# A change to a kernel

A Trainium2 kernel in raw Bass. Each change is traced through the code before it is run; then its result is given, and at the end why.

## The kernel

This version passes the check below. Parts that the changes do not touch are left out, as marked.

~~~python
from contextlib import ExitStack
import concourse.bass as bass
from concourse import mybir
F32 = mybir.dt.float32
BF16 = mybir.dt.bfloat16
ALU = mybir.AluOpType
ACT = mybir.ActivationFunctionType
AX = mybir.AxisListType
P = 128
EPS_RMS = 1e-6
EPS_LN = 1e-5
MASKED = -1e30
def layered_block_kernel(nc, x, attn_norm_w, ffn_norm_w, Wq, Wk, Wv, Wo, Wg, Wu, Wd, m_norm_w, Win, conv_w,
                         conv_b, Wx, A_log, Dp, Wout, gate_W, ln_scale, ln_bias, W1, b1, W2, b2, out):
    B, T, D = x.shape
    HF = D // P
    NC = T // P
    NH, HD = 16, D // 16
    NKV = Wk.shape[2] // HD
    NL = Win.shape[0]
    NS = A_log.shape[2]
    KC = conv_w.shape[2]
# ... lines 23 to 28 stand in the diff
    SCALE = float(HD) ** -0.5
    PRODUCTS = [(0, 0), (0, 1), (1, 0), (1, 1), (0, 2), (2, 0)]
    KR = len(PRODUCTS) * HD
    Q = P // 4
    NG = NS // 4
    NBK = D // Q
    ctx = ExitStack()
    with ctx:
        def sb(name, shape, dt=F32):
            return ctx.enter_context(nc.sbuf_tensor(name, shape, dt))
        sems = []
        def sem(name):
            s = ctx.enter_context(nc.semaphore(name))
            sems.append(s)
            return s
        win = sb("win", [P, NL, HF, 2 * D])
        wxd = sb("wxd", [P, NL, HF, D + 2 * NS])
        dpd = sb("dpd", [P, HF, P])
        wout = sb("wout", [P, NL, HF, D])
        wq = sb("wq", [P, HF, D])
        wk = sb("wk", [P, HF, P])
        wv = sb("wv", [P, HF, NKV * HD])
        wo = sb("wo", [P, NKV // 2, D])
        wg = sb("wg", [P, HF, FF])
        wu = sb("wu", [P, HF, FF])
        wd = sb("wd", [P, FT, D])
        w1 = sb("w1", [P, HF, NE * EH])
        w2 = sb("w2", [P, ET, D])
        b2r = sb("b2r", [NE, D])
# ... lines 58 to 62 left out
        b1c = sb("b1c", [P, ET])
        ident = sb("ident", [P, P])
        identb = sb("identb", [P, P], BF16)
        mean_w = sb("mean_w", [P, P])
        sum4 = sb("sum4", [P, Q])
        maskk = sb("maskk", [P, P], BF16)
        sele = sb("sele", [NE, NE * EH], BF16)
        rank_w = sb("rank_w", [P, NC, NE])
        epsc = sb("epsc", [P, 3])
        delta_pad = sb("delta_pad", [P, HF, KC - 1 + T])
        delta = delta_pad[:, :, KC - 1:KC - 1 + T]
        drep = [sb(f"drep{k}", [P, 4, T]) for k in range(2)]
        urep = [sb(f"urep{k}", [P, 4, T]) for k in range(2)]
        sz = [sb(f"sz{k}", [P, HF, T]) for k in range(2)]
# ... lines 77 to 83 stand in the diff
        crow = [sb(f"crow{k}", [P, T]) for k in range(2)]
        resid = [sb(f"resid{k}", [P, HF, T]) for k in range(3)]
        lg = sb("lg", [P, NC, NE])
        lmx = sb("lmx", [P, NC, 1])
        oh = sb("oh", [P, NC, NE])
        hxn = sb("hxn", [P, HF, T])
        x0h = hxn
        tB = hxn
        hrs = sb("hrs", [P, T])
        parts = sb("parts", [P, 3, HF + 1, T], BF16)
        partsf = parts[:].rearrange("p a h t -> p (a h t)").bitcast(F32)
        of = partsf[:, 0:NKV * T].rearrange("p (g t) -> p g t", g=NKV)
        hA = partsf[:, 0:HF * T].rearrange("p (h t) -> p h t", h=HF)
        xio = partsf[:, 0:NC * D].rearrange("p (c d) -> p c d", c=NC)
        oht = partsf[0:NE, HF * T:HF * T + T]
        ohtb = partsf[:, (HF + 1) * T:(HF + 2) * T].bitcast(BF16)[0:NE, 0:T]
        qst = sb("qst", [P, NH, T], BF16)
        kst = sb("kst", [P, NKV, T], BF16)
        vp = sb("vp", [P, NC, NKV, 2 * HD])
# ... lines 103 to 107 left out
        fin = prob[:, 0:NC * D]
        lns = prob[:, 0:HF * NE].rearrange("p (h e) -> p h e", h=HF)
        lnb = prob[:, HF * NE:2 * HF * NE].rearrange("p (h e) -> p h e", h=HF)
        norms = prob[:, 2 * HF * NE:2 * HF * NE + (NL + 2) * HF].rearrange("p (l h) -> p l h", h=HF)
        anw = norms[:, NL, :]
        fnw = norms[:, NL + 1, :]
        mnw = norms[:, 0:NL, :]
        mx = partsf[:, NKV * T:NKV * T + NC * NH].rearrange("p (c h) -> p c h", c=NC)
        negm = parts[0:NH, 0, 0, :]
        qk_dram = nc.dram_tensor("qk_parts", [3, (HF + 1) * P, T], BF16).ap()
        x0_dram = nc.dram_tensor("x_by_feature", [B, P, HF * T], F32).ap()
        nm_dram = nc.dram_tensor("neg_max", [NH, T], BF16).ap()
        bc_dram = nc.dram_tensor("bc_rows", [B * NL, 2 * NS, T], F32).ap()
        du_dram = nc.dram_tensor("delta_input", [2, 2, HF, P, T], F32).ap()
        gb = prob[:, 0:FT * T].rearrange("p (m t) -> p m t", t=T)
# ... lines 123 to 135 stand in the diff
        s_pool0 = sem("s_pool0")
        loads = [
            (win[:], Win.rearrange("l (h p) n -> p l h n", p=P)),
            (wxd[:], Wx.rearrange("l (h p) n -> p l h n", p=P)),
            (wout[:], Wout.rearrange("l (h p) n -> p l h n", p=P)),
            (wq[:], Wq[0].rearrange("(h p) n -> p h n", p=P)),
            (wk[:, :, 0:P // 2], Wk[0].rearrange("(h p) n -> p h n", p=P)),
            (wk[:, :, P // 2:P], Wk[0].rearrange("(h p) n -> p h n", p=P)),
            (wv[:], Wv[0].rearrange("(h p) n -> p h n", p=P)),
# ... lines 145 to 151 stand in the diff
            (fnw, half(ffn_norm_w[0])),
            (b1c[:], b1.rearrange("(m a) h -> (a h) m", a=P // EH)),
        ]
        for h in range(HF):
            rows = slice(h * P, h * P + P)
            loads += [
                (w1[:, h, :].rearrange("p (e n) -> p e n", e=NE), W1[:, rows, :].rearrange("e p n -> p e n")),
                (gwt[:, h, :], gate_W[:, rows].rearrange("e p -> p e")),
                (lns[:, h, :], ln_scale[:, rows].rearrange("e p -> p e")),
                (lnb[:, h, :], ln_bias[:, rows].rearrange("e p -> p e")),
                (mnw[:, :, h], m_norm_w[:, rows].rearrange("l p -> p l")),
                (cw[:, :, h, :], conv_w[:, rows, :].rearrange("l p k -> p l k")),
                (cb[:, :, h], conv_b[:, rows].rearrange("l p -> p l")),
                (dp[:, :, h], Dp[:, rows].rearrange("l p -> p l")),
            ]
        for l in range(NL):
            for n in range(4):
                loads.append((aneg[n * Q:(n + 1) * Q, l].rearrange("p g b -> p g b"),
                              A_log[l].rearrange("(b d) (g n) -> n d g b", d=Q, n=4)[n]))
        for j in range(4):
            for e in range(2):
                row = 32 * j + e * HD
                loads.append((wo[row:row + HD], Wo[0].rearrange("(b e j i) n -> e j i b n", e=2, j=4, i=HD)[e, j]))
# ... lines 175 to 180 stand in the diff
            @block.gpsimd
            def _(pool):
                count = [0]
                def link(ins):
                    count[0] += 1
                    ins.then_inc(s_pool0, 1)
                    pool.wait_ge(s_pool0, count[0])
                def select(t, fill, cond, base, pattern, row):
                    link(pool.affine_select(out=t, in_=t, compare_op=cond, fill=fill, base=base,
                                            pattern=pattern, channel_multiplier=row))
                for t in (ident, identb, maskk, sele):
                    link(pool.memset(t[:], 0.0))
                select(ident[:], 1.0, ALU.not_equal, 0, [[-1, P]], 1)
                select(identb[:], 1.0, ALU.not_equal, 0, [[-1, P]], 1)
                select(maskk[:], MASKED, ALU.is_ge, 0, [[1, P]], -1)
                select(sele[:].rearrange("e (a n) -> e a n", a=NE), 1.0, ALU.not_equal, 0,
                       [[-1, NE], [0, EH]], 1)
                link(pool.memset(mean_w[:], 1.0 / D))
            @block.scalar
            def _(act):
                act.wait_ge(s_load, 16 * len(loads))
                act.activation(aneg[:], aneg[:], ACT.Exp).then_inc(s_ae, 1)
            @block.tensor
            def _(pe):
                pe.wait_ge(s_load, 16 * len(loads))
                for m in range(ET):
                    for h in range(HF):
                        last = pe.matmul(mb[:, m * NE:(m + 1) * NE], w1[:, h, m * P:(m + 1) * P],
                                         lnb[:, h, :], start=(h == 0), stop=(h == HF - 1))
                last.then_inc(s_b1, 1)
            @block.vector
            def _(dve):
                count = [0]
                def link(ins):
# ... lines 215 to 220 stand in the diff
                    dve.memset(rank_w[:, :, e], float(NE - e))
                dve.memset(dk[:, :, 0:1], 0.0)
                dve.memset(delta_pad[:, :, 0:KC - 1], 0.0)
                dve.memset(vp[:], 1.0)
                dve.memset(qst[KR:P].bitcast(F32), 0.0)
                link(dve.memset(kst[KR:P].bitcast(F32), 0.0))
                dve.memset(kst[KR:KR + 1, :, :], 1.0)
                dve.wait_ge(s_pool0, 6)
                for e in range(2):
                    dve.tensor_reduce(side[:, e:e + 1], ident[:].rearrange("p (j e i) -> p e j i", e=2, i=HD)[:, e],
                                      AX.XY, ALU.add)
                dve.tensor_reduce(sum4[:], ident[:].rearrange("p (j i) -> p i j", i=Q), AX.X, ALU.add)
                dve.wait_ge(s_load, 16 * len(loads))
                for h in range(HF):
                    for w, c in ((wq, anw), (wk, anw), (wv, anw), (wg, fnw), (wu, fnw)):
                        link(dve.tensor_scalar(w[:, h, :], w[:, h, :], c[:, h:h + 1], None, ALU.mult))
                    for l in range(NL):
                        link(dve.tensor_scalar(win[:, l, h, :], win[:, l, h, :], mnw[:, l, h:h + 1], None,
                                               ALU.mult))
                dve.wait_ge(s_ae, 1)
                dve.tensor_scalar(aneg[:], aneg[:], -1.0, None, ALU.mult)
                dve.wait_ge(s_b1, 1)
                for m in range(ET):
                    for a in range(P // EH):
                        rows = slice(a * EH, (a + 1) * EH)
                        e = m * (P // EH) + a
                        dve.tensor_tensor(b1c[rows, m:m + 1], b1c[rows, m:m + 1],
                                          mb[rows, m * NE + e:m * NE + e + 1], ALU.add)
                for h in range(HF):
                    for e in range(NE):
                        dve.tensor_scalar(w1[:, h, e * EH:(e + 1) * EH], w1[:, h, e * EH:(e + 1) * EH],
                                          lns[:, h, e:e + 1], None, ALU.mult)
# ... lines 253 to 264 left out
        m_bc = sem("m_bc")
        m_row = sem("m_row")
        m_kept = sem("m_kept")
# ... lines 268 to 343 left out
        h_st = sem("h_st")
        h_p = sem("h_p")
        h_pv = sem("h_pv")
        h_dl = sem("h_dl")
        h_ri = sem("h_ri")
        h_ot = sem("h_ot")
        h_rw = sem("h_rw")
        h_on = sem("h_on")
        h_wo = sem("h_wo")
        h_r2 = sem("h_r2")
        h_g = sem("h_g")
        h_gc = sem("h_gc")
        h_si = sem("h_si")
        h_u = sem("h_u")
        h_h = sem("h_h")
        h_wd = sem("h_wd")
        MAXB = [[(0, 0), (P, 2)], [(0, 3)], [(0, 1)]]
        EXPB = [[[0], [1], [2], [3]], [[0], [1], [2], [3]], [[0, 1], [2, 3]], [[0, 1, 2, 3]]]
        EXPN = [len(b) for b in EXPB]
        NB = 3
        EXPT = sum(EXPN) * NKV
        def exp_unit(s):
            return sum(EXPN) * (s // NC) + sum(EXPN[0:s % NC])
        def phase_of(q):
            t, pos = divmod(q, 3)
            i, l = ((t, 0), (t - 1, 2), (t, 1))[pos]
            return (i, l) if 0 <= i < B else None
        PHASES = [phase_of(q) for q in range(3 * (B + 1))]
        RANK = {il: e for e, il in enumerate(il for il in PHASES if il is not None)}
        OWN = (4, 7, 12, 15)
        def made(u, own):
            e, n = divmod(u, NS)
            k = e * len(OWN) + sum(1 for j in OWN if j < n)
            return k if own else u - k
        def unit_at(slot):
            q, n = divmod(slot, NS)
# ... lines 380 to 382 left out
            return e, PHASES[q][1], n, NS * e + n
        def tiles_of(n):
            return n // 8, n % 8 // 2, 2 * (n % 2)
        PTS = 2 * NS
        TURN = 3 * PTS
        ATTEND = [(s, part) for s in range(NH) for part in range(2 if s % NC < 2 else 1)]
        HEAD = ([("load",), ("centre",), ("var",), ("scale",), ("norm",)]
# ... lines 390 to 393 left out
                + [("gate", m) for m in range(FT)] + [("silu",)] + [("up", m) for m in range(FT)]
                + [("down", m) for m in range(FT)])
# ... lines 396 to 412 left out
        assert all(len(v) == len(HEAD) and list(v) == sorted(v) for v in PLACE.values())
        CHAIN = [("dve", 0, "gated"), ("pe", 0, "out", 0), ("dve", 1, "added", 0), ("pe", 1, "out", 1), ("dve", 3, "added", 1)]
        BEGIN = [("act", 3, "square"), ("pe", 3, "stat"), ("act", 5, "root"), ("dve", 6, "norm"), ("pe", 7, "xb", 0),
# ... lines 416 to 418 left out
                 ("dve", 15, "conv", 1), ("pe", 16, "rows"), ("act", 16, "row"), ("pe", 17, "dl", 0),
# ... lines 420 to 424 left out
        EXPERT = [("sp", 0, "x0"), ("pe", 2, "mean"), ("dve", 3, "x1"), ("pe", 3, "logits"), ("pe", 4, "var"),
                  ("dve", 5, "centre"), ("act", 5, "square"), ("dve", 7, "pick"), ("pe", 7, "turn"),
# ... lines 427 to 439 left out
        def steps_of(engine):
# ... lines 441 to 457 left out
            for (name, *rest), p in zip(HEAD, PLACE.get(engine, ())):
                at[p % TURN].append(("head", 1 - p // TURN, name, tuple(rest)))
            if engine == "sp":
                at[2 * PTS + 12].append(("head", 2, "fetch", ()))
            return at
        UNITS = {"b": -12, "drive": -1, "decay": -5, "scan": -4, "c": -7, "weigh": 3, "sum": 0}
        def run(engine, units, ends, durings, begins, experts, heads):
            at = steps_of(engine)
            tables = {"end": ends, "during": durings, "begin": begins, "expert": experts, "head": heads}
# ... lines 467 to 469 left out
                        slot, half = divmod(t * TURN + p - UNITS[name], 2)
                        if (now := unit_at(slot)) is not None:
                            units[name](*now, half)
                    for kind, off, name, which in at[p]:
                        if 0 <= t + off < B and name in tables[kind]:
                            tables[kind][name](t + off, *which)
        def sp_program(sp):
            def rows_of(e, first, n):
                g = tiles_of(n)[1]
                return bc_dram[e, first + 4 * g:first + 4 * g + 4, :].rearrange(
                    "n (o t) -> n o t", o=1).broadcast_to([4, Q, T])
            def u_rows_b(e, l, n, u, half):
                if half or n % 2:
# ... lines 483 to 489 stand in the diff
                        sp.wait_ge(u_made, made(2 * (c - 1), True))
                sp.dma_start(brow[c % 2][:], rows_of(e, 0, n)
                             ).then_inc(b_in[c % 2], 16)
            def u_rows_c(e, l, n, u, half):
                if half or n % 2:
                    return
                c = u // 2
                if c >= 2:
                    sp.wait_ge(u_weighed, 2 * (c - 1))
                sp.dma_start(crow[c % 2][:], rows_of(e, NS, n)
                             ).then_inc(c_in[c % 2], 16)
            def m_put(i, l, k, h):
                e = RANK[i, l]
# ... lines 503 to 505 left out
            def m_spread(i, l, k, h):
                e = RANK[i, l]
                sp.wait_ge((d_out, u_out)[k][h], 16 * (e + 1))
                if e > 0:
                    last = NS * (e - 1) + 8 * (h + 1)
                    if k == 0:
                        sp.wait_ge(u_decay, HF * last)
                    else:
                        sp.wait_ge(u_driven, made(last, False))
                        if made(last, True):
                            sp.wait_ge(u_made, made(last, True))
                for j in range(4):
                    sp.dma_start((drep, urep)[k][h][j * Q:(j + 1) * Q], du_dram[e % 2, k, h].rearrange(
                        "(b p) t -> p b t", p=Q)).then_inc((d_in, u_in)[k][h], 16)
# ... lines 520 to 526 stand in the diff
                    sp.wait_ge(e_hp, ET * i)
                sp.dma_start(hxn[:].rearrange("p h t -> p (h t)"),
                             x0_dram[i:i + 1].rearrange("b p t -> (b p) t")).then_inc(e_x0, 16)
            def x_store(i):
                sp.wait_ge(e_fc, 2 * (i + 1))
                sp.dma_start(out[i:i + 1].rearrange("b (c p) d -> p (b c) d", p=P),
                             fin.rearrange("p (c d) -> p c d", c=NC)).then_inc(e_store, 16)
            def h_fetch(j):
                if j > 0:
                    sp.wait_ge(h_wo, HF * j)
                sp.dma_start(xio, x[j:j + 1].rearrange("b (c p) d -> p (b c) d", p=P)).then_inc(h_x, 16)
            def h_load(j):
                sp.wait_ge(h_x0, j + 1)
                sp.dma_start(x0_dram[j:j + 1].rearrange("b p t -> (b p) t"),
                             x0h[:].rearrange("p h t -> p (h t)")).then_inc(h_x0w, 16)
            def h_values(j):
# ... lines 543 to 547 left out
                for n, (kpart, qpart) in enumerate(PRODUCTS):
                    rows = slice(n * HD, (n + 1) * HD)
                    sp.dma_start(qst[rows], qk_dram[qpart, 0:D].rearrange("(h j) t -> j h t", j=HD)
                                 ).then_inc(h_qks, 16)
                    sp.dma_start(kst[rows], qk_dram[kpart, D:D + NKV * HD].rearrange(
                        "(h j) t -> j h t", j=HD)).then_inc(h_qks, 16)
            def h_maxrow(j):
# ... lines 555 to 557 left out
                sp.dma_start(qst[KR:KR + 1].rearrange("o h t -> o (h t)"),
# ... lines 559 to 563 left out
        def pe_program(pe):
            def project(dst, w, src, cols, n=P):
                for h in range(HF):
                    last = pe.matmul(dst, w[:, h, cols:cols + n], src[:, h, :], start=(h == 0), stop=(h == HF - 1))
                return last
# ... lines 569 to 572 left out
            def u_sum(e, l, n, u, half):
# ... lines 574 to 576 left out
                if n == 1:
# ... lines 578 to 581 left out
                    for h in range(HF):
                        last = pe.matmul(yb[:, h, :], dpd[:, h, :], xc[:, h, :], start=True, stop=False)
# ... lines 584 to 589 left out
            def m_out_(i, l, j):
# ... lines 591 to 596 left out
                project(mb[:], wout[:, l], sz[e % 2], j * P).then_inc(m_out, 1)
            def m_stat_(i, l):
# ... lines 599 to 602 left out
                stat(mb[:], mA).then_inc(m_stat, 1)
            def m_xb_(i, l, j):
                e = RANK[i, l]
                pe.wait_ge(m_xn, e + 1)
                if j > 0:
                    pe.wait_ge(m_xbp, HF * e + j)
                project(mb[:], win[:, l], xn, j * P).then_inc(m_xb, 1)
            def m_z_(i, l, j):
                e = RANK[i, l]
                if j == 0:
                    pe.wait_ge(m_xbp, HF * (e + 1))
                else:
                    pe.wait_ge(m_zc, HF * e + j)
                project(mb[:], win[:, l], xn, (HF + j) * P).then_inc(m_z, 1)
# ... lines 617 to 623 stand in the diff
                    pe.wait_ge(m_row, e + 1)
                else:
                    pe.wait_ge(m_delta, HF * e + j)
                project(mb[:], wxd[:, l], xc, j * P).then_inc(m_dl, 1)
            def x_mean(i):
                pe.wait_ge(e_x1, i + 1)
                pe.wait_ge(h_r2, (HF + 1) * min(i + 3, B))
                pe.wait_ge(h_h, FT * min(i + 3, B))
                stat(hb[:, 0, :], resid[i % 3]).then_inc(e_mean, 1)
            def x_logits(i):
                pe.wait_ge(e_cen, i + 1)
                for c in range(NC):
                    for h in range(HF):
                        last = pe.matmul(hb[:, 2, c * NE:(c + 1) * NE], tB[:, h, c * P:(c + 1) * P],
# ... lines 638 to 642 left out
            def x_turn(i):
                pe.wait_ge(e_oh, i + 1)
                for c in range(NC):
                    last = pe.transpose(hb[0:NE, 2, c * P:(c + 1) * P], oh[:, c, :], ident[:])
                last.then_inc(e_oht, 1)
            def x_up(i, m):
# ... lines 649 to 653 left out
                project(hb[:, m % 2, :], w1, tB, m * P).then_inc(e_hp, 1)
# ... lines 655 to 664 left out
            def x_back(i):
                pe.wait_ge(e_fin, i + 1)
                for b, bank in enumerate((2, 0)):
                    for c in range(2):
                        for h in range(HF):
                            last = pe.transpose(hb[:, bank, c * D + h * P:c * D + h * P + P],
                                                eA[:, h, (2 * b + c) * P:(2 * b + c + 1) * P], ident[:])
                    last.then_inc(e_ft, 1)
            def h_load(j):
# ... lines 674 to 678 left out
                for h in range(HF):
                    for c in range(NC):
# ... lines 681 to 685 left out
            def h_norm(j, m, bank):
                pe.wait_ge(h_sq, 2 * j + m)
                stat(hb[:, bank, :], hxn).then_inc(h_stat, 1)
            def h_qk(j, part):
                pe.wait_ge(h_xn, 2 * j + 1)
                if part < HF:
                    project(hb[:, part, :], wq, hxn, part * P)
                else:
                    project(hb[:, 2, :], wk, hxn, 0).then_inc(h_q, 1)
            def h_values(j):
                pe.wait_ge(h_lo2, j + 1)
                for c in range(NC):
                    for h in range(HF):
                        last = pe.matmul(hb[:, 0, c * 64:(c + 1) * 64], hxn[:, h, c * P:(c + 1) * P],
                                         wv[:, h, :], start=(h == 0), stop=(h == HF - 1))
                last.then_inc(h_v, 1)
            def h_max(j, h):
# ... lines 703 to 705 left out
                for b in range(NB):
                    if h > 0:
                        pe.wait_ge(h_mx, NB * (NH * j + h - 1) + b + 1)
                    for col, c in MAXB[b]:
                        n = (c + 1) * P
                        pe.matmul(hb[:, b, col:col + n], qst[0:KR, h, c * P:n], kst[0:KR, h // 4, 0:n],
                                  start=True, stop=False)
                        last = pe.matmul(hb[:, b, col + n - P:col + n], maskk[:], identb[:], start=False, stop=True)
                    last.then_inc(h_s, 1)
            def h_maxrow(j):
                pe.wait_ge(h_mx, NB * NH * (j + 1))
                for c in range(NC):
                    last = pe.transpose(hb[0:NH, 0, c * P:(c + 1) * P], mx[:, c, :], ident[:])
                last.then_inc(h_mt, 1)
            def h_attend(j, s, part):
                a, c = divmod(s, NC)
                n = T - c * P
                if s == 0:
                    pe.wait_ge(h_nms, 16 * (j + 1))
                for b, heads in list(enumerate(EXPB[c]))[2 * part:2 * part + 2]:
                    w = exp_unit(s) + b
                    if w >= 2:
# ... lines 728 to 736 stand in the diff
                a, c = divmod(s, NC)
                n = T - c * P
                pe.wait_ge(h_p, EXPT * j + exp_unit(s + 1))
                if c == 0 and a > 0:
                    pe.wait_ge(h_ot, NKV * j + a)
                v = prob_of(s)
                for k in range(4):
                    last = pe.matmul(hb[32 * k:32 * k + 32, 2, c * P:T], vp[:, c, a, :], v[:, k * n:(k + 1) * n],
                                     start=(c == 0), stop=(c == NC - 1))
                last.then_inc(h_pv, 1)
            def h_attn_out(j, part):
                pe.wait_ge(h_on, NKV * (j + 1))
                for a in range(0, NKV, 2):
# ... lines 750 to 777 stand in the diff
                 "back": x_back},
                {"load": h_load, "centre": h_mean, "var": lambda j: h_norm(j, 1, 0), "q": h_qk, "v": h_values,
                 "max": h_max, "maxrow": h_maxrow, "attend": h_attend, "last": lambda j: h_weigh(j, NH - 1),
                 "wo": h_attn_out, "fms": lambda j: h_norm(j, 2, 2), "gate": h_ffn_gate, "up": h_ffn_up,
                 "down": h_ffn_down})
        def act_program(act):
            def exp_and_log():
                act.preload_act_table_set("natural_log_exp_and_others")
            def root(dst, src, eps, ln, rs_sem, n):
                act.activation(dst, src, ACT.Ln, bias=epsc[:, eps:eps + 1]).then_inc(ln, 1)
                act.wait_ge(ln, n)
                act.activation(dst, dst, ACT.Exp, scale=-0.5).then_inc(rs_sem, 1)
            def inverse(rs, inv, var, eps, ln, rs_sem, n):
                act.activation(inv, var, ACT.Ln, bias=epsc[:, eps:eps + 1]).then_inc(ln, 1)
# ... lines 792 to 813 left out
            def m_root(i, l):
                e = RANK[i, l]
                act.wait_ge(m_stat, e + 1)
                root(mb[:], mb[:], 0, m_ln, m_rs, e + 1)
            def m_pad(i, l, j):
# ... lines 819 to 823 left out
                act.activation(delta[:, j, :], mb[:], ACT.Copy).then_inc(m_xbp, 1)
            def m_zcopy(i, l, j):
# ... lines 826 to 829 left out
                act.activation(sz[e % 2][:, j, :], mb[:], ACT.Copy).then_inc(m_zc, 1)
            def m_tap_(i, l, h):
# ... lines 832 to 837 left out
                act.activation(mb[:], delta_pad[:, h, 0:T], ACT.Identity, bias=cb[:, l, h:h + 1],
                               scale=cw[:, l, h, 0:1]).then_inc(m_tap, 1)
            def m_silus(i, l):
                e = RANK[i, l]
                if e > 0:
                    act.wait_ge(u_skip, e)
                act.preload_act_table_set("silu_and_others")
                act.wait_ge(m_zc, HF * (e + 1))
                act.activation(sz[e % 2][:], sz[e % 2][:], ACT.Silu).then_inc(m_zs, 1)
                m_silu(i, l, 0)
                m_tap_(i, l, 1)
                m_silu(i, l, 1)
                exp_and_log()
            def m_silu(i, l, h):
                e = RANK[i, l]
                act.wait_ge(m_conv, HF * e + h + 1)
                act.activation(xc[:, h, :], mb[:], ACT.Silu).then_inc(m_xc, 1)
# ... lines 855 to 861 stand in the diff
                    act.wait_ge(u_skip, e)
                for h in range(HF):
                    last = act.activation(dpd[:, h, :], ident[:], ACT.Identity, scale=dp[:, l, h:h + 1])
                last.then_inc(m_diag, 1)
            def m_soft_(i, l, h):
                e = RANK[i, l]
                k = HF * e + h
                act.wait_ge(m_dl, k + 1)
                v = mA[:, h, :]
                act.activation(v, mb[:], ACT.Abs).then_inc(m_exp, 1)
                act.wait_ge(m_exp, 2 * k + 1)
                act.activation(v, v, ACT.Exp, scale=-1.0).then_inc(m_exp, 1)
                act.wait_ge(m_exp, 2 * k + 2)
# ... lines 875 to 888 left out
            def x_turned(i):
                act.wait_ge(e_oht, i + 1)
                act.activation(oht, hb[0:NE, 2, :], ACT.Copy)
                act.activation(ohtb, hb[0:NE, 2, :], ACT.Copy).then_inc(e_ohc, 1)
# ... lines 893 to 901 left out
            def x_fetch(i):
                for b, bank in enumerate((2, 0)):
                    act.wait_ge(e_ft, 2 * i + b + 1)
                    act.activation(fin[:, b * 2 * D:(b + 1) * 2 * D], hb[:, bank, :], ACT.Copy).then_inc(e_fc, 1)
            def h_load(j):
                act.wait_ge(h_tr, j + 1)
                act.activation(x0h[:], hb[:, 0:2, :], ACT.Copy).then_inc(h_x0, 1)
            def h_square(j, src):
                act.wait_ge(h_x0w, 16 * (j + 1))
                act.activation(hxn[:], src, ACT.Square).then_inc(h_sq, 1)
# ... lines 912 to 927 left out
            def h_first(j):
                act.wait_ge(h_q, j + 1)
                act.activation(parts[:, 0], hb[:], ACT.Copy).then_inc(h_hi, 1)
            def h_mid_(j):
                act.wait_ge(h_lo1, j + 1)
                act.activation(parts[:, 1], hb[:], ACT.Copy).then_inc(h_mid, 1)
            def h_values(j):
                act.wait_ge(h_v, j + 1)
                for e in range(2):
                    last = act.activation(vp[:, :, e::2, e * HD:(e + 1) * HD], hb[:, 0, 0:NC * 64].rearrange(
                        "p (c g j) -> p c g j", c=NC, g=NKV)[:, :, e::2, :], ACT.Copy)
                last.then_inc(h_vp, 1)
            def h_negmax(j):
                act.wait_ge(h_mt, j + 1)
                act.activation(negm, hb[0:NH, 0, :], ACT.Copy, scale=-1.0).then_inc(h_nm, 1)
            def h_probs(j, s, part):
                c = s % NC
# ... lines 945 to 948 left out
                for b, heads in list(enumerate(EXPB[c]))[2 * part:2 * part + 2]:
                    w = exp_unit(s) + b
                    act.wait_ge(h_st, EXPT * j + w + 1)
                    act.activation(v[:, heads[0] * n:(heads[-1] + 1) * n], hb[:, w % 2, 0:len(heads) * n],
                                   ACT.Exp, scale=SCALE).then_inc(h_p, 1)
                if c == 0 and part == 1 and s > 0:
                    h_take(j, s // NC - 1)
                if c == 2 and s > NC:
                    h_inv(j, s // NC - 1)
            def h_take(j, a):
                act.wait_ge(h_pv, NH * j + NC * (a + 1))
                act.activation(of[:, a, :], hb[:, 2, :], ACT.Copy).then_inc(h_ot, 1)
            def h_inv(j, a):
                act.wait_ge(h_rw, NKV * j + a + 1)
                act.activation(hrs[:], hrs[:], ACT.Ln).then_inc(h_dl, 1)
                act.wait_ge(h_dl, NKV * j + a + 1)
                act.activation(hrs[:], hrs[:], ACT.Exp, scale=-1.0).then_inc(h_ri, 1)
            def h_last(j):
                h_take(j, NKV - 1)
                h_inv(j, NKV - 1)
            def h_fms(j):
# ... lines 970 to 983 stand in the diff
                {"square": m_square, "root": m_root, "pad": m_pad, "zcopy": m_zcopy, "silus": m_silus, "row": m_row_,
                 "tap": lambda i, l: m_tap_(i, l, 0), "soft": m_soft_, "diag": m_diagonal},
                {"square": x_square, "root": x_root, "root2": x_root2, "turned": x_turned, "gelus": x_gelus,
                 "fetch": x_fetch},
                {"load": h_load, "var": h_var, "scale": h_scale, "norm": h_norm,
                 "qk": h_first, "mid": h_mid_, "v": h_values, "maxrow": h_negmax, "attend": h_probs,
                 "last": h_last, "fms": h_fms, "fnorm": h_fnorm, "gate": h_gate,
                 "silu": h_silu})
        def dve_program(dve):
            own = [0]
            def link(ins):
                own[0] += 1
                ins.then_inc(m_own, 1)
                dve.wait_ge(m_own, own[0])
            def over_halves(v, n=HF):
                return v.rearrange("p (a t) -> p a t", a=1).broadcast_to([P, n, T])
            def u_scan(e, l, n, u, half):
                if half == 0 and n in OWN:
# ... lines 1002 to 1006 left out
                    dve.tensor_tensor(state[u % NR][:], urep[bh][:, b:b + 2, :], over_halves(brow[c % 2][:]), ALU.mult
# ... lines 1008 to 1013 left out
                dve.tensor_tensor_scan(v, dk[:, half, :], v, 0.0, ALU.mult, ALU.add).then_inc(u_scanned, 1)
            def m_gated(i, l):
                e = RANK[i, l]
                dve.wait_ge(m_zs, e + 1)
                for h in range(HF):
                    dve.wait_ge(u_summed, NS * e + 8 * (h + 1))
                    v = sz[e % 2][:, h, :]
                    dve.tensor_tensor(v, v, yb[:, h, :], ALU.mult).then_inc(m_yg, 1)
            def m_added(i, l, j):
                e = RANK[i, l]
                dve.wait_ge(m_out, HF * e + j + 1)
                v = resid[i % 3][:, j, :]
                dve.tensor_tensor(v, v, mb[:], ALU.add).then_inc(m_res, 1)
            def m_norm(i, l):
# ... lines 1028 to 1034 stand in the diff
                dve.wait_ge(m_xbp, HF * e + h + 1)
                dve.wait_ge(m_tap, HF * e + h + 1)
                for k in range(1, KC):
                    if k > 1:
                        link(last)
                    last = dve.scalar_tensor_tensor(out=mb[:], in0=delta_pad[:, h, k:k + T],
                                                    scalar=cw[:, l, h, k:k + 1], in1=mb[:],
                                                    op0=ALU.mult, op1=ALU.add)
                last.then_inc(m_conv, 1)
            def m_step(i, l, h):
                e = RANK[i, l]
                dve.wait_ge(m_soft, HF * e + h + 1)
                dve.scalar_tensor_tensor(out=delta[:, h, :], in0=mb[:], scalar=0.0, in1=mA[:, h, :],
                                         op0=ALU.max, op1=ALU.add).then_inc(m_delta, 1)
            def m_drive(i, l, h):
                e = RANK[i, l]
                dve.wait_ge(m_delta, HF * e + h + 1)
                dve.tensor_tensor(mA[:, h, :], delta[:, h, :], xc[:, h, :], ALU.mult).then_inc(m_inp, 1)
            def x_x1(i):
# ... lines 1054 to 1056 left out
                dve.tensor_tensor(v[:], v[:], hxn[:], ALU.add).then_inc(e_x1, 1)
# ... lines 1058 to 1060 left out
            def x_pick(i):
# ... lines 1062 to 1066 left out
                step(dve.tensor_copy(lg[:], hb[:, 2, 0:NC * NE].rearrange("p (c e) -> p c e", c=NC)))
                step(dve.tensor_reduce(lmx[:], lg[:], AX.X, ALU.max))
                step(dve.tensor_tensor(lg[:], lg[:], lmx[:].broadcast_to([P, NC, NE]), ALU.is_ge))
                step(dve.tensor_tensor(lg[:], lg[:], rank_w[:], ALU.mult))
                step(dve.tensor_reduce(lmx[:], lg[:], AX.X, ALU.max))
                dve.tensor_tensor(oh[:], lg[:], lmx[:].broadcast_to([P, NC, NE]), ALU.is_equal).then_inc(e_oh, 1)
            x_own = [0]
            def x_scale(i):
                dve.wait_ge(e_rs, 2 * i + 1)
                dve.tensor_tensor(hrs[:], hrs[:], hb[:, 1, :], ALU.mult).then_inc(e_vr, 1)
                dve.tensor_tensor(tB[:], tB[:], over_halves(hb[:, 0, :]), ALU.mult).then_inc(x_scaled, 1)
            def x_norm(i):
                dve.wait_ge(e_rs, 2 * i + 2)
                dve.wait_ge(x_scaled, i + 1)
                dve.tensor_tensor(tB[:], tB[:], over_halves(hb[:, 1, :]), ALU.mult).then_inc(e_xn, 1)
            def x_masked(i):
                for m in range(ET):
# ... lines 1084 to 1086 left out
                    dve.tensor_tensor(v, v, hb[:, 2, :], ALU.mult).then_inc(e_hm, 1)
# ... lines 1088 to 1093 left out
            def h_scale(j):
# ... lines 1095 to 1098 left out
                dve.tensor_tensor(hms, hms, hb[:, 0, :], ALU.mult).then_inc(h_vr, 1)
                dve.tensor_tensor(resid[j % 3][:], hA[:], over_halves(hb[:, 1, :]), ALU.mult).then_inc(h_cen, 1)
            def h_norm(j):
                dve.wait_ge(h_cen, 2 * j + 2)
                dve.wait_ge(h_rs, 3 * j + 2)
                dve.tensor_tensor(hxn[:], resid[j % 3][:], over_halves(hb[:, 2, :]), ALU.mult).then_inc(h_xn, 1)
# ... lines 1105 to 1122 left out
            def h_normalise(j, a):
                dve.wait_ge(h_ri, NKV * j + a + 1)
                last = dve.scalar_tensor_tensor(out=of[:, a, :], in0=of[:, a, :], scalar=side[:, a % 2:a % 2 + 1],
                                                in1=hrs[:], op0=ALU.mult, op1=ALU.mult)
# ... lines 1127 to 1130 left out
            def h_attended(j, s, part):
                if part:
                    return
                if s % NC == 1 and s > NC:
                    h_sums(j, s // NC - 1)
                if s % NC == 3 and s > NC:
                    h_normalise(j, s // NC - 1)
            def h_last(j):
                h_sums(j, NKV - 1)
                h_normalise(j, NKV - 1)
            def h_attn_out(j, part):
                dve.wait_ge(h_wo, HF * j + part + 1)
                v = resid[j % 3][:, part, :]
                dve.tensor_tensor(v, v, hb[:, part, :], ALU.add).then_inc(h_r2, 1)
            def h_fnorm(j):
                dve.wait_ge(h_rs, 3 * (j + 1))
# ... lines 1147 to 1157 stand in the diff
                    v = resid[j % 3]
                    dve.tensor_tensor(v[:], v[:], hb[:, 0:2, :], ALU.add).then_inc(h_r2, 1)
            run("dve", {"scan": u_scan}, {"gated": m_gated, "added": m_added}, {},
                {"norm": m_norm, "conv": m_conv_, "step": m_step, "drive": m_drive},
                {"x1": x_x1, "centre": x_centre, "pick": x_pick, "scale": x_scale, "norm": x_norm,
                 "masked": x_masked, "final": x_final},
                {"centre": h_centre, "scale": h_scale, "norm": h_norm, "qk": h_rest, "mid": h_third,
                 "max": h_max, "attend": h_attended, "last": h_last, "wo": h_attn_out, "fnorm": h_fnorm,
                 "up": h_up, "down": h_down})
        def pool_program(pool):
            def over_halves(v):
                return v.rearrange("p (a t) -> p a t", a=1).broadcast_to([P, HF, T])
            def u_weigh(e, l, n, u, half):
                if half:
# ... lines 1172 to 1176 left out
                pool.tensor_tensor(v[:], v[:], over_halves(crow[c % 2][:]), ALU.mult).then_inc(u_weighed, 1)
            def u_drive(e, l, n, u, half):
# ... lines 1179 to 1187 left out
                pool.tensor_tensor(state[u % NR][:], urep[bh][:, b:b + 2, :], over_halves(brow[c % 2][:]), ALU.mult
# ... lines 1189 to 1216 left out
~~~

## The check

Each version is built for the chip and then run in the instruction-level simulator with its race detector on. The run must end, and the outputs must be finite and agree with the reference within bounds. A version can fail by a data race, a semaphore race, a deadlock, NaN or inf, wrong values, a read of memory that it has not written, or a refusal by the build. The simulator fills memory that was never written with NaN and refuses most reads of bytes that still belong to an earlier tile.

## Change 1, to the kernel above

~~~diff
--- before.py
+++ after.py
@@ -23,6 +23,8 @@
     FF = Wg.shape[2]
     FT = -(-FF // P)
     FR = FF - (FT - 1) * P
+    F0 = P // 2 - FR
+    assert F0 >= 0
     NE, _, EH = W1.shape
     ET = NE * EH // P
     G = NS // 2
@@ -77,7 +79,7 @@
         xc = sb("xc", [P, HF, T])
         xn = sb("xn", [P, HF, T])
         mA = sb("mA", [P, HF, T])
-        bcrow = xn[0:2 * NS, 0, :]
+        bcrow = xn[:, 0, 0:P]
         NR = 5
         state = [sb(f"state{k}", [P, 2, T]) for k in range(NR)]
         brow = [sb(f"brow{k}", [P, T]) for k in range(2)]
@@ -123,13 +125,14 @@
         def prob_of(s):
             return prob[:, 4 * T:] if s % 2 else prob[:, 0:4 * T]
         def gate_tile(m):
-            return gb[:, m, :]
+            return gb[:, m, :] if m < FT - 1 else gb[:, m, 0:T // 2]
         hb = ctx.enter_context(nc.psum_tensor("hb", [P, 3, T], F32))
         dk = ctx.enter_context(nc.psum_tensor("dk", [P, HF, T], F32))
         yb = ctx.enter_context(nc.psum_tensor("yb", [P, HF, T], F32))
         mb = ctx.enter_context(nc.psum_tensor("mb", [P, T], F32))
         half = lambda v: v.rearrange("(h p) -> p h", p=P)
         s_load = sem("s_load")
+        s_wd0 = sem("s_wd0")
         s_b1 = sem("s_b1")
         s_ae = sem("s_ae")
         s_dve0 = sem("s_dve0")
@@ -145,7 +148,8 @@
             (wg[:], Wg[0].rearrange("(h p) n -> p h n", p=P)),
             (wu[:], Wu[0].rearrange("(h p) n -> p h n", p=P)),
             (wd[:, 0:FT - 1, :], Wd[0, 0:(FT - 1) * P].rearrange("(m p) n -> p m n", p=P)),
-            (wd[0:FR, FT - 1, :], Wd[0, (FT - 1) * P:FF]),
+            (wd[F0:P // 2, FT - 1, :], Wd[0, (FT - 1) * P:FF]),
+            (wd[P // 2 + F0:P, FT - 1, :], Wd[0, (FT - 1) * P:FF]),
             (w2[:], W2.rearrange("(m a) h n -> (a h) m n", a=P // EH)),
             (b2r[:], b2),
             (anw, half(attn_norm_w[0])),
@@ -175,6 +179,7 @@
         with nc.Block() as block:
             @block.sync
             def _(sp):
+                sp.wait_ge(s_wd0, 1)
                 for dst, src in loads:
                     with nc.allow_non_contiguous_dma(reason="small columns, once"):
                         sp.dma_start(dst, src).then_inc(s_load, 16)
@@ -215,6 +220,7 @@
                     count[0] += 1
                     ins.then_inc(s_dve0, 1)
                     dve.wait_ge(s_dve0, count[0])
+                dve.memset(wd[:, FT - 1, :], 0.0).then_inc(s_wd0, 1)
                 for k in range(3):
                     dve.memset(epsc[:, k:k + 1], (EPS_RMS, EPS_LN, 1.0)[k])
                 for e in range(NE):
@@ -483,7 +489,7 @@
                     return
                 c = u // 2
                 if n == 0:
-                    sp.wait_ge(m_kept, 16 * (e + 1))
+                    sp.wait_ge(m_kept, 16 * NC * (e + 1))
                 if c >= 2:
                     sp.wait_ge(u_driven, made(2 * (c - 1), False))
                     if made(2 * (c - 1), True):
@@ -520,7 +526,9 @@
             def m_keep(i, l):
                 e = RANK[i, l]
                 sp.wait_ge(m_row, e + 1)
-                sp.dma_start(bc_dram[e], bcrow).then_inc(m_kept, 16)
+                for c in range(NC):
+                    sp.dma_start(bc_dram[e, :, c * P:(c + 1) * P], bcrow[c * 2 * NS:(c + 1) * 2 * NS]
+                                 ).then_inc(m_kept, 16)
             def x_x0(i):
                 sp.wait_ge(h_u, FT * min(i + 3, B))
                 if i + 2 >= B and i > 0:
@@ -617,7 +625,11 @@
             def m_rows(i, l):
                 e = RANK[i, l]
                 pe.wait_ge(m_xc, HF * (e + 1))
-                project(mb[0:2 * NS, :], wxd[:, l], xc, D, 2 * NS).then_inc(m_bc, 1)
+                for h in range(HF):
+                    for c in range(NC):
+                        last = pe.matmul(mb[c * 2 * NS:(c + 1) * 2 * NS, 0:P], wxd[:, l, h, D:D + 2 * NS],
+                                         xc[:, h, c * P:(c + 1) * P], start=(h == 0), stop=(h == HF - 1))
+                last.then_inc(m_bc, 1)
             def m_dl_(i, l, j):
                 e = RANK[i, l]
                 if j == 0:
@@ -728,9 +740,11 @@
                         pe.wait_ge(h_p, EXPT * j + w - 1)
                     for k, head in enumerate(heads):
                         pe.matmul(hb[:, w % 2, k * n:(k + 1) * n], kst[:, a, c * P:(c + 1) * P],
-                                  qst[:, 4 * a + head, c * P:T], start=True, stop=False)
-                        last = pe.matmul(hb[:, w % 2, k * n:k * n + P], identb[:], maskk[:], start=False, stop=True)
-                    last.then_inc(h_st, 1)
+                                  qst[:, 4 * a + head, c * P:T], start=(k == 0), stop=False)
+                    nh = len(heads)
+                    pe.matmul(hb[:, w % 2, 0:nh * n].rearrange("p (k n) -> p k n", k=nh)[:, :, 0:P], identb[:],
+                              maskk[:].rearrange("p (a n) -> p a n", a=1).broadcast_to([P, nh, P]),
+                              start=False, stop=True).then_inc(h_st, 1)
                 if part == 0 and s > 0:
                     h_weigh(j, s - 1)
             def h_weigh(j, s):
@@ -750,28 +764,38 @@
                     last = pe.matmul(hb[:, part, :], wo[:, a // 2, part * P:(part + 1) * P], of[:, a, :],
                                      start=(a == 0), stop=(a == NKV - 2))
                 last.then_inc(h_wo, 1)
+            def h_project(w, m):
+                if m < FT - 1:
+                    return project(hb[:, m % 3, :], w, hxn, m * P)
+                for h in range(HF):
+                    for k in range(2):
+                        last = pe.matmul(hb[k * P // 2:(k + 1) * P // 2, m % 3, 0:T // 2], w[:, h, FF - P // 2:FF],
+                                         hxn[:, h, k * T // 2:(k + 1) * T // 2], start=(h == 0), stop=(h == HF - 1))
+                return last
             def h_ffn_gate(j, m):
-                n = P if m < FT - 1 else FR
                 if m == 0:
                     pe.wait_ge(h_xn, 2 * (j + 1))
                 if m >= 3:
                     pe.wait_ge(h_gc, FT * j + m - 2)
-                project(hb[0:n, m % 3, :], wg, hxn, m * P, n).then_inc(h_g, 1)
+                h_project(wg, m).then_inc(h_g, 1)
             def h_ffn_up(j, m):
-                n = P if m < FT - 1 else FR
                 pe.wait_ge(h_gc, FT * j + (FT - 2 + m if m < 3 else FT))
                 if m >= 3:
                     pe.wait_ge(h_h, FT * j + m - 2)
-                project(hb[0:n, m % 3, :], wu, hxn, m * P, n).then_inc(h_u, 1)
+                h_project(wu, m).then_inc(h_u, 1)
             def h_ffn_down(j, m):
-                n = P if m < FT - 1 else FR
                 if m == 0:
                     pe.wait_ge(h_h, FT * (j + 1))
+                if m < FT - 1:
+                    for k in range(HF):
+                        pe.matmul(hb[:, k, :], wd[:, m, k * P:(k + 1) * P], gate_tile(m), start=(m == 0), stop=False)
+                    return
                 for k in range(HF):
-                    last = pe.matmul(hb[:, k, :], wd[0:n, m, k * P:(k + 1) * P], gate_tile(m)[0:n],
-                                     start=(m == 0), stop=(m == FT - 1))
-                if m == FT - 1:
-                    last.then_inc(h_wd, 1)
+                    for q in range(2):
+                        rows = slice(q * P // 2, (q + 1) * P // 2)
+                        last = pe.matmul(hb[:, k, q * T // 2:(q + 1) * T // 2], wd[rows, m, k * P:(k + 1) * P],
+                                         gate_tile(m)[rows], start=False, stop=True)
+                last.then_inc(h_wd, 1)
             run("pe", {"sum": u_sum}, {"out": m_out_}, {},
                 {"stat": m_stat_, "xb": m_xb_, "z": m_z_, "rows": m_rows, "dl": m_dl_},
                 {"mean": x_mean, "logits": x_logits, "var": x_var, "turn": x_turn, "up": x_up, "down": x_down,
@@ -855,7 +879,7 @@
             def m_row_(i, l):
                 e = RANK[i, l]
                 act.wait_ge(m_bc, e + 1)
-                act.activation(bcrow, mb[0:2 * NS, :], ACT.Copy).then_inc(m_row, 1)
+                act.activation(bcrow, mb[:, 0:P], ACT.Copy).then_inc(m_row, 1)
             def m_diagonal(i, l):
                 e = RANK[i, l]
                 if e > 0:
@@ -970,14 +994,14 @@
                 act.wait_ge(h_r2, (HF + 1) * j + HF)
                 h_square(j, resid[j % 3][:])
             def h_gate(j, m):
-                n = P if m < FT - 1 else FR
+                n = T if m < FT - 1 else T // 2
                 act.wait_ge(h_g, FT * j + m + 1)
-                act.activation(gate_tile(m)[0:n], hb[0:n, m % 3, :], ACT.Copy).then_inc(h_gc, 1)
+                act.activation(gate_tile(m), hb[:, m % 3, 0:n], ACT.Copy).then_inc(h_gc, 1)
             def h_silu(j):
                 act.preload_act_table_set("silu_and_others")
                 act.wait_ge(h_gc, FT * (j + 1))
                 act.activation(gb[:, 0:FT - 1], gb[:, 0:FT - 1], ACT.Silu)
-                act.activation(gb[0:FR, FT - 1], gb[0:FR, FT - 1], ACT.Silu).then_inc(h_si, 1)
+                act.activation(gate_tile(FT - 1), gate_tile(FT - 1), ACT.Silu).then_inc(h_si, 1)
                 exp_and_log()
             exp_and_log()
             run("act", {"decay": u_decay_}, {}, {},
@@ -1028,7 +1052,7 @@
                 e = RANK[i, l]
                 dve.wait_ge(m_rs, e + 1)
                 if e > 0:
-                    dve.wait_ge(m_kept, 16 * e)
+                    dve.wait_ge(m_kept, 16 * NC * e)
                 dve.tensor_tensor(xn[:], resid[i % 3][:], over_halves(mb[:]), ALU.mult).then_inc(m_xn, 1)
             def m_conv_(i, l, h):
                 e = RANK[i, l]
@@ -1147,11 +1171,11 @@
                 dve.wait_ge(h_r2, (HF + 1) * j + HF)
                 dve.tensor_tensor(hxn[:], resid[j % 3][:], over_halves(hb[:, 2, :]), ALU.mult).then_inc(h_xn, 1)
             def h_up(j, m):
-                n = P if m < FT - 1 else FR
+                n = T if m < FT - 1 else T // 2
                 dve.wait_ge(h_si, j + 1)
                 dve.wait_ge(h_u, FT * j + m + 1)
-                v = gate_tile(m)[0:n]
-                dve.tensor_tensor(v, v, hb[0:n, m % 3, :], ALU.mult).then_inc(h_h, 1)
+                v = gate_tile(m)
+                dve.tensor_tensor(v, v, hb[:, m % 3, 0:n], ALU.mult).then_inc(h_h, 1)
             def h_down(j, m):
                 if m == FT - 1:
                     dve.wait_ge(h_wd, j + 1)
~~~

### Trace

1. The hunks, in order.
 - `F0 = P // 2 - FR` with an assert.
 - `bcrow` becomes `xn[:, 0, 0:P]`.
 - `gate_tile` of the last tile becomes `[P, T/2]`; new semaphore `s_wd0`.
 - Loads: the FR tail rows of `wd` are loaded twice, at F0 and at 64+F0. SP waits on `s_wd0`; DVE clears `wd[:, FT-1]` and increments it.
 - `m_kept` thresholds go from 16 to 16*NC, with NC DMAs in `m_keep`.
 - `m_rows`: NC column-tile matmuls per h into `mb`; `m_row_` copies `mb[:, 0:P]`.
 - `h_attend`: start only at k == 0, one broadcast mask matmul.
 - `h_project`, `h_ffn_gate`, `h_ffn_up`, `h_ffn_down`: folded last tile.
 - `h_gate`, `h_silu`, `h_up`: the matching half-width shapes.
 - `m_norm`: new `m_kept` threshold.

2. Sizes. `hb` is `[P, 3, T]` in fp32, and `x_back` puts 2*D columns in one bank, so T = 512 and D = 256 are consistent: HF = 2, NC = 4, HD = 16, NKV = 4. `OWN` ends at 15 and `bcrow` was `2*NS` rows, so NS = 16 and 2*NS = 32. Thus `c * 2 * NS` gives partitions 0, 32, 64, 96 and the four chunks fill exactly 128. FF is not printed; the fold needs FR <= 64, which the assert demands. Take FF = 682 as an illustration: FT = 6, FR = 42, F0 = 22.

3. `wd` preparation. Could the memset land over loaded rows? `dve.memset(wd[:, FT - 1, :], 0.0).then_inc(s_wd0, 1)` is the first DVE instruction shown after `link`, and SP waits for 1 before any load. The DVE waits for nothing before it, so there is no cycle. The two loads write rows 22..63 and 86..127; rows 0..21 and 64..85 stay zero. `s_load` is awaited as `16 * len(loads)`, so the extra entry counts itself. The memset's completion precedes every load, and thus every use that follows `s_load`. Closed.

4. Feature mapping. The last tile uses `w[:, h, FF - P // 2:FF]`, columns 618..681. Row i of either half is feature 618+i. The first tail feature, 640, is row 22 = F0, matching the `wd` placement. Rows 0..21 repeat features already in tile 4, but meet zero `wd` rows. Their gate and up values are finite, being ordinary projections, so zero times them is zero. No double count.

5. Projection into PSUM. For h = 0, k = 0 writes `hb[0:64, 2, 0:256]` with start, then k = 1 writes `hb[64:128, 2, 0:256]` with start. Does the second start clear the first's bits? The Trainium skill, PSUM page, puts the zero region at one bank times the quadrants written: quadrants 0-1 against 2-3, so the groups are independent. At h = 1 both accumulate. The column tiles start at 0 and 64, and M is 64. `k * T // 2` gives 0 and 256. `last` follows all four in PE order. ACT then reads `hb[:, 2, 0:256]`, all of it written.

6. Gate flow. `h_gate` writes `gb[:, 5, 0:256]`, `h_silu` transforms the same region, and `h_up` multiplies by `hb[:, 2, 0:256]`. Columns 256..511 of that slot are never read: silu's first call covers only `0:FT - 1`. Waits `h_g`, `h_gc`, `h_u`, `h_h` still count FT per block. Partition shapes agree at 128.

7. Down projection. At m = 0, start clears banks 0 and 1; m = 1..4 accumulate. At m = 5, q = 0 uses partitions 0..63 into columns 0..255 and q = 1 uses 64..127 into columns 256..511, all start=False with bits set by earlier trips. Tokens match: half q of the gate tile holds tokens 256q onward. Both operands start at the same partition, 0 or 64, legal row positions. The removed `if m == FT - 1` increment is replaced by the last trip's `last.then_inc(h_wd, 1)`, once per block.

8. The neighbours in step 7: is there a conflict between q = 0 and q = 1? They come from different 64-row tiles and write the same bank and quadrants. The PSUM page warns that two TensorE writes from different row tiles of one tiling mode into one bank and quadrant raise a collision on silicon. They write disjoint columns, on one engine in program order, so values and byte races are unaffected; no printed line orders them beyond the PE queue. Whether the race detector applies the row-tile rule is not settled by the code. This stays open as a risk.

9. Row projection. For h = 0, c = 0..3 start at `mb[32c:32c+32, 0:128]`, one quadrant each; h = 1 accumulates. The final matmul increments `m_bc` once. `m_xc` at HF*(e+1) is incremented after ACT's reads of `mb`, so the rewrite of the bank is ordered. ACT copies `mb[:, 0:128]`, all written. The next PE write, `m_dl_` j = 0, waits `m_row`.

10. `bcrow` now covers partitions 32..127 of `xn`. Could ACT overwrite `xn` under the z matmuls? `m_silus` waits `m_zc` for both halves before producing `m_xc`, and `m_rows` waits `m_xc`; ACT waits `m_bc`. All `xn` projections have ended. The next writer, `m_norm`, waits `16 * NC * e` = 64 at e = 1, exactly four DMAs.

11. `m_keep` sends `bcrow[32c:32c+32]` to `bc_dram[e, :, 128c:128c+128]`: token 128c+t, correct. Four DMAs share `m_kept`, but both printed waits demand the full total. The next batch needs `m_row` e+2, which lies behind `m_norm`'s wait on this batch, so later increments cannot fill an earlier count. `u_rows_b` at e waits 64*(e+1).

12. `h_attend`. Tile c = 3 has n = 128 and four heads in one bank. k = 0 clears the bank's bits; k = 1..3 find clear bits at their columns and overwrite, setting them. The mask matmul covers `[:, :, 0:128]`, 4*128 = 512 columns, and adds. At c = 2, n = 256, two heads, columns 0..127 and 256..383 get the mask. At c = 0 and 1, nh = 1. `maskk` is broadcast on the moving side only, and a step-0 read is a plain element step. From w = 2 on, the bank's previous readers are held by `h_p` before k = 0, so the bank-wide clear hurts no live group. The increment on the mask matmul follows all heads.

13. Forecast. Every counter, index and write-before-read traced closes. The riskiest new access is the pair of row-tile matmuls in `h_ffn_down`; for values it is covered by `start=False`, disjoint columns and PE order, leaving only a possible bank-conflict report. A pass is the likelier result, with a bank conflict as the main alternative.

Verdict before the run: it passes the check (chance of passing: 80 in 100).

### Result

The version failed with a data race.

~~~text
PsumBankConflict: PSUM bank conflict (core 0): PE WRITE(hb) and the earlier PE WRITE(hb) both use PSUM bank 0, partitions 0-31, and nothing orders them: the earlier instruction is PE instruction #383 and engine PE is only synchronized with PE instructions through #372. PSUM collision: two Tensor Engine matmuls from different row tiles (stationary operands at SBUF partitions 0 and 64, tiling mode 64x128) write the same PSUM bank quadrant (partitions 0-127 and 0-127) without ordering. The PE array runs different row tiles of one tiling mode concurrently; on trn2 this is NRT error 1004 (PSUM_COLLISION) at 4 or more fp32 columns per matmul and silently wrong sums at 1-2 columns.
Prior Instruction I-9327 :  PE Matmult out=[dt.float32@hb_set:[[1536, 128], [1, 256]]] in=[dt.float32@prob_set+2560:[[3584, 64], [1, 256]], dt.float32@wd_set+1280:[[1536, 64], [1, 128]]] start_tensor_calc=False stop_tensor_calc=True tile_size=(64, 128) tile_position=(0, 0) 
Current Instruction I-9328 :  PE Matmult out=[dt.float32@hb_set+256:[[1536, 128], [1, 256]]] in=[dt.float32@prob_set+231936:[[3584, 64], [1, 256]], dt.float32@wd_set+99584:[[1536, 64], [1, 128]]] start_tensor_calc=False stop_tensor_calc=True tile_size=(64, 128) tile_position=(64, 0) 
  Fi
~~~

## Trying a fix

Step 8 names this fault: in `h_ffn_down`, #383 (I-9327, row tile 0) and I-9328 (row tile 64) write bank 0, while PE is synchronized only through #372. Their column halves share quadrants, so a completion wait must separate all `q` = 0 matmuls from `q` = 1.

~~~diff
--- before.py
+++ after.py
@@ -364,4 +364,5 @@
         h_h = sem("h_h")
         h_wd = sem("h_wd")
+        h_wlow = sem("h_wlow")
         MAXB = [[(0, 0), (P, 2)], [(0, 3)], [(0, 1)]]
         EXPB = [[[0], [1], [2], [3]], [[0], [1], [2], [3]], [[0, 1], [2, 3]], [[0, 1, 2, 3]]]
@@ -791,9 +792,12 @@
                         pe.matmul(hb[:, k, :], wd[:, m, k * P:(k + 1) * P], gate_tile(m), start=(m == 0), stop=False)
                     return
-                for k in range(HF):
-                    for q in range(2):
-                        rows = slice(q * P // 2, (q + 1) * P // 2)
+                for q in range(2):
+                    rows = slice(q * P // 2, (q + 1) * P // 2)
+                    for k in range(HF):
                         last = pe.matmul(hb[:, k, q * T // 2:(q + 1) * T // 2], wd[rows, m, k * P:(k + 1) * P],
                                          gate_tile(m)[rows], start=False, stop=True)
+                    if q == 0:
+                        last.then_inc(h_wlow, 1)
+                        pe.wait_ge(h_wlow, j + 1)
                 last.then_inc(h_wd, 1)
             run("pe", {"sum": u_sum}, {"out": m_out_}, {},
~~~

Both banks receive row tile 0 first, and the wait on the last of these matmuls puts their completion before row tile 64. The count is one per block and cannot block itself. `h_wd` still follows the final matmul, and sums and columns are unchanged. Remaining risks are the extra semaphore and the later `m_rows` and `m_keep` paths, which this stop may have hidden; both trace as ordered, so a pass is likely. Chance of passing: 86 in 100.

The patched version stopped with an error in the simulator.

~~~text
RuntimeError: I-9330: start=False matmul into hb outside an open accumulation group in that PSUM bank (none started, already stopped, or the data belongs to another group): missing start=True?
~~~

### A second try, on top of the first

The first fault is gone: no bank conflict is reported now. The first patch fell short, because another fault of the change lay behind it. I-9330 is likely the first `q` = 1 matmul: #383 was I-9327, `q` = 0 on bank 0, with its bank 1 partner and the wait following. At m = 0 each bank's group opens over all T columns, and m = 1 to FT - 2 keep it open with `stop=False`. At m = FT - 1 the change's line `gate_tile(m)[rows], start=False, stop=True)` runs twice per bank. The `q` = 0 matmul closes the bank's group, so the `q` = 1 matmul, with `start=False`, finds none open. The repair must leave `start=False`, which preserves the sums, and stop only at `q` = 1. `h_project` and `m_rows` put their stops in separate quadrants; `h_attend` stops once.

~~~diff
--- before.py
+++ after.py
@@ -796,5 +796,5 @@
                     for k in range(HF):
                         last = pe.matmul(hb[:, k, q * T // 2:(q + 1) * T // 2], wd[rows, m, k * P:(k + 1) * P],
-                                         gate_tile(m)[rows], start=False, stop=True)
+                                         gate_tile(m)[rows], start=False, stop=(q == 1))
                     if q == 0:
                         last.then_inc(h_wlow, 1)
~~~

Each bank's group now stays open through `q` = 0 and closes at `q` = 1, whose columns it opened at m = 0; the wait still orders the row tiles. The DVE reads both banks only after `h_wd`. The stop covers half the columns, but `h_attend` already closes a bank from part of its columns and ran ahead of this point. The unreached `m_rows` and `m_keep` remain the main risk, and their counts trace as closed. Chance of passing: 86 in 100.

The patched version passed the check.

The pass confirms wait and `stop` flag together; the version was not run on a chip. "must separate all `q` = 0 matmuls from `q` = 1" asks too much: pairs in different banks may overlap. The patch cures the fault but gives up that overlap.

## Why change 1 failed

The rule that decides the case is by bank and quadrant, as step 8 took it from the Trainium skill's PSUM page: row tiles of one tiling mode collide there even at disjoint columns. Each matmul here covers 256 fp32 columns, so the fault is real on a chip. Before the change the tail used `wd[0:n, ...]`, one row tile at partition 0 per bank.

The second fault is one of the simulator's bookkeeping. A matmul with `stop=True` closed the bank's accumulation group there, and the later one here with `start=False` needed an open group. On hardware the stop flag has no observable effect, so moving it changes no sum.

The trace in hindsight. Step 8 reached the exact pair and quoted the rule, then set it aside: "They write disjoint columns, on one engine in program order, so values and byte races are unaffected". Disjoint columns do not help, and queue order does not keep two row tiles apart, since the array runs them concurrently.

Calling the detector's coverage unsettled did not justify the pass either: the printed lines break a stated hardware rule with no wait between them. Step 13 repeated the error by naming "PE order" as the cover. `rows = slice(q * P // 2, (q + 1) * P // 2)` with `hb[:, k, ...]` as output showed the fault before the run.

Step 7 looked at `start=False` and the bits, but not at `stop=True` on both halves of a bank, which the patched version sets only for `q` = 1.

Step 5 is sound: its matmuls are column tiles writing different partitions of one bank. The illustrative FT = 6 in step 2 agrees with the message's offset 2560 = 5·512.

To carry over. When a change issues matmuls whose operands start at different partitions, check the bank and quadrants each output touches: different row tiles of one tiling mode that share a bank and a quadrant need a semaphore wait or an explicit drain between them, whatever their columns and issue order. For the simulator, let only the last matmul of an accumulation group in each bank and quadrant carry the stop.
